# A change to a kernel

A Trainium2 kernel in Tile for eight cores. Each change is traced through the code before it is run; then its result is given, and at the end why.

## The inputs

From the reference program:

~~~python
kernel_name = 'mk_metaformer_d1_conv_nhwc256_r2_0e5ce5'
~~~

The reference program's inputs, by name, type and shape, before any split over the cores:

~~~text
x: bfloat16 [1, 192, 192, 128]
L0_conv_l_pair: bfloat16 [1, 192, 192, 128]
L0_conv_protein_pair: bfloat16 [1, 192, 192, 128]
L0_conv_inter_pair: bfloat16 [1, 192, 192, 128]
L0_conv_z_mask: bfloat16 [1, 192, 192]
L0_conv_ln_g: bfloat16 [128]
L0_conv_ln_b: bfloat16 [128]
L0_conv_lnc_g: bfloat16 [64]
L0_conv_lnc_b: bfloat16 [64]
L0_conv_Wg1: bfloat16 [128, 64]
L0_conv_bg1: bfloat16 [64]
L0_conv_Wg2: bfloat16 [128, 64]
L0_conv_bg2: bfloat16 [64]
L0_conv_Wg3: bfloat16 [128, 64]
L0_conv_bg3: bfloat16 [64]
L0_conv_W1: bfloat16 [128, 64]
L0_conv_b1: bfloat16 [64]
L0_conv_W2: bfloat16 [128, 64]
L0_conv_b2: bfloat16 [64]
L0_conv_W3: bfloat16 [128, 64]
L0_conv_b3: bfloat16 [64]
L0_conv_Wend: bfloat16 [128, 128]
L0_conv_bend: bfloat16 [128]
L0_conv_Wsum: bfloat16 [64, 128]
L0_conv_bsum: bfloat16 [128]
L0_ffn_Wr: bfloat16 [128, 8]
L0_ffn_br: bfloat16 [8]
L0_ffn_W1: bfloat16 [8, 128, 256]
L0_ffn_b1: bfloat16 [8, 256]
L0_ffn_W2: bfloat16 [8, 256, 128]
L0_ffn_b2: bfloat16 [8, 128]
L0_ffn_gamma: bfloat16 [128]
L0_ffn_beta: bfloat16 [128]
~~~

## The kernel

This version passes the check below. Parts that the changes do not touch are left out, as marked.

~~~python
import concourse.bass as bass
import concourse.tile as tile
from concourse import mybir
from concourse.libnrt import PhysicalAddress, logical_to_physical_core_id
from concourse.kernels.custom_comms.operand import get_peer_info
from concourse.masks import make_identity
A = mybir.ActivationFunctionType
ALU = mybir.AluOpType
AX = mybir.AxisListType
BF = mybir.dt.bfloat16
F32 = mybir.dt.float32
I32 = mybir.dt.int32
RG = [list(range(8))]
MAGIC = float(0x5F3759DF)
NTOK = 192 * 192
# ... lines 16 to 25 left out
def kernel(tc, ins, outs):
    nc = tc.nc
    V, S, P, T, SP = nc.vector, nc.scalar, nc.gpsimd, nc.tensor, nc.sync
# ... lines 29 to 33 left out
    ):
        wk = tc.sbuf_pool(name="work", bufs=2)
        wk_cm, wk = wk, wk.__enter__()
# ... lines 37 to 39 left out
            tile = staticmethod(lambda sh, dt, name, tag: smp.tile(sh, dt, name=name, tag=tag, bufs=2 if tag == "tr" else 1))
        class _St:
            tile = staticmethod(lambda sh, dt, name, tag: smp.tile(sh, dt, name=name, tag="st", bufs=1))
        trp, stp = _Tr, _St
        def mm(n=128, name="mm"):
            return mmp.tile([128, 2, 512], F32, name=name, tag="mm")
        ident = cst.tile([128, 128], BF, name="ident")
# ... lines 47 to 51 left out
        def load_row(v, u, nm):
            t = wk.tile([128, 2, 6, 128], BF, name=nm, tag="nat", bufs=4)
            SP.dma_start(
# ... lines 55 to 57 left out
        def load_col(v, u, nm, perm):
            t = wk.tile([96, 2, 8, 128], BF, name=nm, tag="nat", bufs=4)
            if perm:
                for hi in range(2):
                    SP.dma_start(out=t[:, hi], in_=v[:, 8 * u:8 * u + 8, :].rearrange(
                        "(a h b) k c -> h a b k c", h=2, b=4)[hi])
# ... lines 64 to 109 stand in the diff
        ind2 = cst.tile([128, 2], BF, name="ind2")
# ... lines 111 to 166 stand in the diff
            y = wk.tile([128, 64], F32, name="nwy", tag="nwy", bufs=2)[:, :n]
            t = wk.tile([128, 64], F32, name="nwt", tag="nwt", bufs=2)[:, :n]
            w = wk.tile([128, 64], F32, name="nww", tag="nww", bufs=2)[:, :n]
            return [
                lambda: S.activation(m2, m, A.Square),
                lambda: V.scalar_tensor_tensor(v, e2, eps, m2, ALU.add, ALU.subtract),
            ] + rsqrt_steps(v, y, t, w, dst, gain)
        def rsqrt_steps(v, y, t, w, dst, gain=1.0):
            return [
                lambda: V.tensor_scalar(t.bitcast(I32), v.bitcast(I32), 1, None, ALU.logical_shift_right),
                lambda: V.tensor_scalar(y.bitcast(I32), t.bitcast(I32), -1.0, MAGIC, ALU.mult, ALU.add),
                lambda: V.scalar_tensor_tensor(t, y, 1.0, y, ALU.mult, ALU.mult),
                lambda: V.tensor_tensor(t, t, v, ALU.mult),
                lambda: V.tensor_scalar(w, t, 0.375 * gain, -1.25 * gain, ALU.mult, ALU.add),
# ... lines 181 to 189 stand in the diff
                f()
        GX = (1.0 + 1e-5) ** -0.5
        EX = 1e-11 / (1.0 + 1e-5)
        def bcast(rs, h, name):
            bc = trp.tile([128, 768], BF, name=name, tag="bc")
            for a in range(6):
                T.transpose(bc[:, 128 * a:128 * a + 128], rs[:, h, a:a + 1].to_broadcast([128, 128]), ident[:])
            return bc
# ... lines 198 to 201 left out
        def gate(xs, gi, vi, dst):
            G = mm(name="G")
            W = mm(name="Vv")
            for j in range(2):
                for h in range(2):
                    c0 = 768 * h + 384 * j
                    T.matmul(G[64 * h:64 * h + 64, j, 0:384], wc[:, 64 * gi:64 * gi + 64], xs[:, c0:c0 + 384],
                             start=True, stop=True)
            for j in range(2):
                for h in range(2):
                    c0 = 768 * h + 384 * j
# ... lines 213 to 216 left out
            V.scalar_tensor_tensor(dst.rearrange("p (j n) -> p j n", j=2), W[:, :, 0:384], colb[:, vi:vi + 1],
                                   sg[:], ALU.add, ALU.mult)
            main_op()
        d_ab1 = big.tile([96, 2, 8, 192], BF, name="d_ab1", offset=0)
        d_ab2 = big.tile([96, 2, 8, 192], BF, name="d_ab2", offset=6144)
        d_pp = big.tile([96, 2, 8, 192], BF, name="d_pp", offset=12288)
        d_lp = big.tile([96, 2, 8, 192], BF, name="d_lp", offset=18432)
        recv = big.tile([128, 12, 192], BF, name="recv", offset=73728)
        ssum = big.tile([9, 8], F32, name="ssum", offset=96768)
        shared = [d_ab1, d_ab2, d_pp, d_lp, recv, ssum]
        with tc.collective(replica_groups=RG, shared_outs=[t[:] for t in shared], sems=7) as cc:
            sems = cc.sems
            xraw = big.tile([128, 6, 768], BF, name="xraw", offset=78336)
# ... lines 230 to 242 stand in the diff
            nats, raws, rss, xss, sts, items, later = {}, {}, {}, {}, {}, [], []
            def load(t, u):
                if t == 0:
                    return x_nat[u]
                if t == 3:
                    return load_row(ipv, u, f"ip_nat{u}")
                return load_col((lpv, ppv)[t - 1], u, f"nat{t}_{u}", t == 2)
            def stage_a(i):
                t, u, h = i // 6, i % 6 // 2, i % 2
# ... lines 252 to 270 stand in the diff
                if i >= 9 and i % 2:
                    P.tensor_tensor(sqs[i][:], raws[i], raws[i], ALU.mult)
                else:
                    V.tensor_tensor(sqs[i][:], raws[i], raws[i], ALU.mult)
                    main_op()
            def stage_st(i):
                t = i // 6
                if i % 6 == 0:
                    sts[t] = stp.tile([128, 36, 2], F32, name="st", tag="st")
                for a in range(6):
                    c = 6 * (i % 6) + a
                    T.matmul(sts[t][:, c, 0:1], raws[i][:, a * 128:(a + 1) * 128], inv[:], start=True, stop=True)
# ... lines 283 to 303 left out
            def send_units(dst, src, u, sem):
                n = 0
                for h in range(2):
                    n += cc.remote_dma_broadcast_einops(
                        dst[32 * u:32 * u + 32, h],
                        src[64 * h:64 * h + 64, u].rearrange("c (k n) -> c k n", k=4),
                        remote_sem=sem, rearrange="R (S c) k n -> S (R k) c n")
                return n
            tot = {1: 0, 2: 0, 0: 0}
            def g_ab1(u):
                ab1 = wk.tile([128, 768], BF, name="ab1", tag="ab1", bufs=2)
                gate(xss[0, u], 0, 1, ab1[:])
                def mask():
                    P.tensor_tensor(s_ab1[:, u], ab1[:], m_hc[:, u], ALU.mult)
                    tot[0] += send_units(d_ab1, s_ab1, u, sems[0])
                    if u == 2:
                        cc.wait_inc(sems[0], tot[0], acquire=[d_ab1[:]])
                later.append(mask)
            def g_ab2(u, hr):
# ... lines 323 to 339 left out
                def send():
# ... lines 341 to 346 left out
                    n = cc.remote_dma_broadcast_einops(d_ab2[:], s_ab2m[:], remote_sem=sems[1],
                                                       rearrange="R p h S f -> S p h R f")
                    cc.wait_inc(sems[1], n, acquire=[d_ab2[:]])
                if u == 2 and hr == 1:
                    later.append(send)
            def g_col(t, u):
                if u == 0:
                    s_g[t] = wk.tile([128, 3, 768], BF, name=f"s_c{t}", tag="s_gate", bufs=2)
                dst, sem = (d_lp, sems[3]) if t == 1 else (d_pp, sems[2])
                gate(xss[t, u], 0 if t == 1 else 2, 1 if t == 1 else 3, s_g[t][:, u])
                def send():
                    if t == 2:
                        tot[t] += send_units(dst, s_g[t], u, sem)
                    elif u == 2:
                        for h in range(2):
                            tot[t] += cc.remote_dma_broadcast_einops(
                                dst[:, h], s_g[t][64 * h:64 * h + 64].rearrange("c u (k n) -> c (u k) n", k=4),
                                remote_sem=sem, rearrange="R (S c) k n -> S (R k) c n")
                    if u == 2:
                        cc.wait_inc(sem, tot[t], acquire=[dst[:]])
# ... lines 367 to 371 left out
            def g_ip(u):
                gip = wk.tile([128, 768], BF, name="gip", tag="gip", bufs=2)
                gate(xss[3, u], 0, 1, gip[:])
                later.append(lambda: P.tensor_tensor(abip[:, u], abip[:, u], gip[:], ALU.mult))
            def g_e(b):
                E = mm(name="E")
                for j in range(2):
                    c0 = 768 * b + 384 * j
                    T.matmul(E[:, j, 0:384], wc[:, 384:512], xs_x[:, c0:c0 + 384], start=True, stop=True)
                S.activation(gm[:, b].rearrange("p (j n) -> p j n", j=2), E[:, :, 0:384], A.Sigmoid,
                             bias=colb[:, 6:7])
            def stage_c(t, u):
                if t == 0:
                    return [lambda: g_ab1(u), lambda: g_ab2(u, 0), lambda: g_ab2(u, 1)]
# ... lines 386 to 398 stand in the diff
                        f()
                    if items:
                        items.pop(0)()
                    elif idle and (0, 2) in xss and i > LAG + 8:
                        idle.pop(0)()
                    if 0 <= i - LAG < 24:
                        stage_b(i - LAG)
                    if i < 24:
                        stage_sq(i)
# ... lines 408 to 525 stand in the diff
                for a in range(6):
                    for h in range(2):
                        T.transpose(bc[64 * h:64 * h + 64, 128 * a:128 * a + 128],
# ... lines 529 to 571 stand in the diff
                    T.matmul(Xp[:, j, 0:384], ones[0:1, :], beta3[:].rearrange("o a b -> o (a b)"), start=True, stop=False)
                    for a in range(3):
                        q = 3 * j + a
                        T.matmul(Xp[:, j, 128 * a:128 * a + 128], x1[b][:].rearrange("p (t a) -> p a t", a=6)[:, q], ident[:],
                                 start=False, stop=a == 2)
                x1b[b] = wk.tile([128, 768], BF, name=f"x1b{b}", bufs=1)
                S.copy(x1b[b][:].rearrange("p (j n) -> p j n", j=2), Xp[:, :, 0:384])
            stot = cst.tile([9, 1], F32, name="stot")
            V.tensor_reduce(stot[:], ssum[:], AX.X, ALU.add)
            lg = stp.tile([128, 8], F32, name="lg", tag="st")
            T.matmul(lg[:], stot[:].to_broadcast([9, 128]), rmat[:], start=True, stop=True)
# ... lines 583 to 609 left out
            V.tensor_tensor(tw[:, 5:6], sm[:, 49:50], sm[:, 48:49], ALU.subtract)
            S.activation(tw[:, 6:7], tw[:, 5:6], A.Exp, scale=tw[:, 4:5])
            V.tensor_scalar(tw[:, 7:8], tw[:, 6:7], 1.0, None, ALU.add)
            V.reciprocal(tw[:, 2:3], tw[:, 7:8])
            V.tensor_tensor(tw[:, 3:4], tw[:, 6:7], tw[:, 2:3], ALU.mult)
# ... lines 615 to 618 left out
            for k, e in enumerate(es):
                V.tensor_copy(w1s[:, k], w1c[:].rearrange("p (e f) -> p e f", e=8)[:, bass.ds(e, 1), :].rearrange("p o f -> p (o f)"))
                V.tensor_copy(b1s[:, k], b1c[:].rearrange("p (e h) -> p e h", h=2)[:, bass.ds(e, 1), :].rearrange("p o f -> p (o f)"))
# ... lines 622 to 629 stand in the diff
            for k in range(2):
                V.tensor_scalar(wd2[:, k:k + 1], iot[:], idf[0:8, k:k + 1], tw[0:8, 2 + k:3 + k], ALU.is_equal, ALU.mult)
            wd = cst.tile([8, 1], BF, name="wd")
            V.tensor_tensor(wd[:], wd2[:, 0:1], wd2[:, 1:2], ALU.add)
# ... lines 634 to 669 left out
                v = wk.tile([128, 64], F32, name="nwv", tag="nwv", bufs=3)
# ... lines 671 to 682 left out
        with tc.collective(replica_groups=RG, shared_outs=[t[:] for t in alls], sems=6) as cc:
            gsem = cc.sems
            ov = out[:, :, :, :].rearrange("b (r v) s c -> (b r) (v s c)", v=24).rearrange(
                "r (w p n) -> w p r n", w=6, p=128)
            for arm in tc.SwitchCoreId([mybir.EngineType.Pool, mybir.EngineType.SP], n=128):
# ... lines 688 to 692 left out
                if r != 0:
                    dst = core(0)
                    mask = get_peer_info(arm.pa, dst).peer_dma_mask
                    for b in range(6):
                        cc.remote_dma(alls[b][:, r, :], ot[b][:], remote_sem=gsem[b], pid=dst.pnc,
                                      routing_id=dst.rid, dma_engine_mask=mask)
                else:
                    cc.wait_entry_barrier(synchronizes=[])
# ... lines 701 to 703 left out
                    for b in range(6):
                        cc.wait_inc(gsem[b], n, acquire=[alls[b][:]])
# ... lines 706 to 709 left out
~~~

## The check

Each version is built for the chip and then run in the instruction-level simulator with its race detector on. The run must end, and the outputs must be finite and agree with the reference within bounds. A version can fail by a data race, a semaphore race, a deadlock, NaN or inf, wrong values, a read of memory that it has not written, or a refusal by the build. The simulator fills memory that was never written with NaN and refuses most reads of bytes that still belong to an earlier tile. Tile gives a tile its slot at its first write; tiles of one tag take their slots in the order in which the code first writes them, while other ready work may be reordered; a deadlock over slots is found when the kernel is built.

## Change 1, to the kernel above

~~~diff
--- before.py
+++ after.py
@@ -64,46 +64,22 @@
                 return t
             SP.dma_start(out=t[:], in_=v[:, 8 * u:8 * u + 8, :].rearrange("(i p) k c -> p i k c", p=96))
             return t
+        ET = mybir.EngineType
         x_nat = [load_row(xv, u, f"x_nat{u}") for u in range(3)]
-        mrow = cst.tile([1, 24 * 192], BF, name="mrow")
-        SP.dma_start(out=mrow[:], in_=ins["L0_conv_z_mask"][:, :, :].rearrange("b r s -> b (r s)"))
-        mnat = cst.tile([24, 192], BF, name="mnat")
-        SP.dma_start(out=mnat[:], in_=ins["L0_conv_z_mask"][:, :, :].rearrange("b r s -> (b r) s"))
         wraw = big.tile([128, 512], BF, name="wraw", offset=53760)
         rows = cst.tile([1, 1408], BF, name="rows")
         offs = {}
         pos = 0
-        wnames = ["Wg1", "W1", "Wg2", "W2", "Wg3", "W3", "Wend"]
-        for n in wnames:
-            w = ins["L0_conv_" + n]
-            wd = w.shape[1]
-            S.dma_start(out=wraw[:, pos:pos + wd], in_=w[:, :])
-            pos += wd
-        pos = 0
-        for n in ["L0_conv_bg1", "L0_conv_b1", "L0_conv_bg2", "L0_conv_b2", "L0_conv_bg3", "L0_conv_b3",
-                  "L0_conv_bend", "L0_conv_ln_g", "L0_conv_ln_b", "L0_conv_lnc_g", "L0_conv_lnc_b",
-                  "L0_conv_bsum", "L0_ffn_gamma", "L0_ffn_beta", "L0_ffn_br"]:
-            b = ins[n]
-            wd = b.shape[0]
-            (P if "ln" in n or "bg" in n else S).dma_start(out=rows[:, pos:pos + wd], in_=b[:].unsqueeze(0))
+        for n in ["L0_conv_ln_g", "L0_conv_ln_b", "L0_conv_lnc_g", "L0_conv_lnc_b", "L0_conv_bg1", "L0_conv_b1",
+                  "L0_conv_bg2", "L0_conv_b2", "L0_conv_bg3", "L0_conv_b3", "L0_conv_bend", "L0_conv_bsum"]:
+            wd = ins[n].shape[0]
+            P.dma_start(out=rows[:, pos:pos + wd], in_=ins[n][:].unsqueeze(0))
             offs[n] = (pos, wd)
             pos += wd
         def row(n):
             o, w = offs[n]
             return rows[:, o:o + w]
-        m_hc = big.tile([128, 3, 768], BF, name="m_hc", offset=49152)
-        for h in range(2):
-            SP.dma_start(
-                out=m_hc[64 * h:64 * h + 64],
-                in_=ins["L0_conv_z_mask"][:, :, :].rearrange(
-                    "b (u h k) s -> h b u (k s)", u=3, h=2)[h].to_broadcast([64, 3, 768]))
-        wsraw = cst.tile([64, 128], BF, name="wsraw")
-        S.dma_start(out=wsraw[:], in_=ins["L0_conv_Wsum"][:, :])
-        cmat = cst.tile([128, 128], BF, name="cmat")
-        V.tensor_scalar(cmat[:], ident[:], 1.0 / 128, None, ALU.subtract)
-        cmat64 = cst.tile([64, 64], BF, name="cmat64")
-        V.tensor_scalar(cmat64[:], ident[0:64, 0:64], 1.0 / 64, None, ALU.subtract)
-        ones = cst.tile([8, 128], BF, name="ones")
+        ones = cst.tile([128, 128], BF, name="ones")
         V.memset(ones[:], 1.0)
         inv = cst.tile([128, 1], BF, name="inv")
         V.memset(inv[:], 1.0 / 128)
@@ -111,56 +87,88 @@
         V.memset(ind2[:], 0.0)
         V.memset(ind2[0:64, 0:1], 1.0 / 64)
         V.memset(ind2[64:128, 1:2], 1.0 / 64)
-        pc = stp.tile([128, 512], F32, name="pc", tag="st")
-        for j, n in enumerate(["L0_conv_ln_g", "L0_conv_ln_b"]):
-            T.matmul(pc[:, j:j + 1], row(n), ones[0:1, 0:1], start=True, stop=True)
-        for j, n in enumerate(["L0_conv_lnc_g", "L0_conv_lnc_b"]):
-            T.matmul(pc[0:64, 2 + j:3 + j], row(n), ones[0:1, 0:1], start=True, stop=True)
+        warm = cst.tile([128, 8], F32, name="warm")
+        S.activation(warm[:, 0:1], inv[:], A.Sigmoid)
+        cmat = cst.tile([128, 128], BF, name="cmat")
+        V.tensor_scalar(cmat[:], ident[:], 1.0 / 128, None, ALU.subtract)
+        cmat64 = cst.tile([64, 64], BF, name="cmat64")
+        V.tensor_scalar(cmat64[:], ident[0:64, 0:64], 1.0 / 64, None, ALU.subtract)
+        pwm = trp.tile([128, 1024], BF, name="pwm", tag="tr")
+        for k in range(16):
+            T.transpose(pwm[:, 128 * (k % 8):128 * (k % 8) + 128], ident[:], ident[:])
+        pos = 0
+        for n in ["Wg1", "W1", "Wg2", "W2", "Wg3", "W3", "Wend"]:
+            w = ins["L0_conv_" + n]
+            wd = w.shape[1]
+            S.dma_start(out=wraw[:, pos:pos + wd], in_=w[:, :])
+            pos += wd
+        mnat = cst.tile([24, 192], BF, name="mnat")
+        SP.dma_start(out=mnat[:], in_=ins["L0_conv_z_mask"][:, :, :].rearrange("b r s -> (b r) s"))
+        wsraw = cst.tile([64, 128], BF, name="wsraw")
+        SP.dma_start(out=wsraw[:], in_=ins["L0_conv_Wsum"][:, :])
+        m_hc = big.tile([128, 3, 768], BF, name="m_hc", offset=49152)
+        for h in range(2):
+            SP.dma_start(
+                out=m_hc[64 * h:64 * h + 64],
+                in_=ins["L0_conv_z_mask"][:, :, :].rearrange(
+                    "b (u h k) s -> h b u (k s)", u=3, h=2)[h].to_broadcast([64, 3, 768]))
         lncol = cst.tile([128, 4], F32, name="lncol")
-        V.tensor_copy(lncol[:, 0:2], pc[:, 0:2])
-        V.tensor_copy(lncol[0:64, 2:4], pc[0:64, 2:4])
         lnb = cst.tile([128, 2], BF, name="lnb")
-        V.tensor_copy(lnb[:, 0:1], pc[:, 1:2])
-        V.tensor_copy(lnb[0:64, 1:2], pc[0:64, 3:4])
         wscl = big.tile([128, 512], BF, name="wscl", offset=54784)
-        V.tensor_scalar(wscl[:], wraw[:], lncol[:, 0:1], None, ALU.mult)
-        pw = mm(name="pw")
-        T.matmul(pw[:, 0, :], cmat[:], wscl[:], start=True, stop=True)
         wc = cst.tile([128, 512], BF, name="wc")
-        S.copy(wc[:], pw[:, 0, :])
-        pb = stp.tile([128, 512], F32, name="pb", tag="st")
-        bn = ["L0_conv_bg1", "L0_conv_b1", "L0_conv_bg2", "L0_conv_b2", "L0_conv_bg3", "L0_conv_b3"]
-        for j, n in enumerate(bn):
+        colb = cst.tile([128, 8], F32, name="colb")
+        row2 = big.tile([1, 4, 128], BF, name="row2", offset=55808)
+        wss = cst.tile([64, 128], BF, name="wss")
+        wsc = cst.tile([128, 128], BF, name="wsc")
+        bsrow = cst.tile([1, 128], BF, name="bsrow")
+        mask2 = cst.tile([96, 2, 24], BF, name="mask2")
+        def prep_a():
+            pc = mm(name="pc")[:, 0, :]
+            for j, n in enumerate(["L0_conv_ln_g", "L0_conv_ln_b"]):
+                T.matmul(pc[:, j:j + 1], row(n), ones[0:1, 0:1], start=True, stop=True)
+            for j, n in enumerate(["L0_conv_lnc_g", "L0_conv_lnc_b"]):
+                T.matmul(pc[0:64, 2 + j:3 + j], row(n), ones[0:1, 0:1], start=True, stop=True)
+            V.tensor_copy(lncol[:, 0:2], pc[:, 0:2])
+            V.tensor_copy(lncol[0:64, 2:4], pc[0:64, 2:4])
+            V.tensor_copy(lnb[:, 0:1], pc[:, 1:2])
+            V.tensor_copy(lnb[0:64, 1:2], pc[0:64, 3:4])
+            V.tensor_scalar(wscl[:], wraw[:], lncol[:, 0:1], None, ALU.mult)
+            V.tensor_scalar(wss[:], wsraw[:], lncol[0:64, 2:3], None, ALU.mult)
+        def prep_b():
+            pw = mm(name="pw")
+            T.matmul(pw[:, 0, :], cmat[:], wscl[:], start=True, stop=True)
             for h in range(2):
-                o = pb[64 * h:64 * h + 64, j:j + 1]
-                T.matmul(o, wraw[:, 64 * j:64 * j + 64], lnb[:, 0:1], start=True, stop=False)
-                T.matmul(o, row(n), ones[0:1, 0:1], start=False, stop=True)
-        T.matmul(pb[:, 6:7], wraw[:, 384:512], lnb[:, 0:1], start=True, stop=False)
-        T.matmul(pb[:, 6:7], row("L0_conv_bend"), ones[0:1, 0:1], start=False, stop=True)
-        T.matmul(pb[:, 7:8], wsraw[:], lnb[0:64, 1:2], start=True, stop=False)
-        T.matmul(pb[:, 7:8], row("L0_conv_bsum"), ones[0:1, 0:1], start=False, stop=True)
-        colb = cst.tile([128, 8], F32, name="colb")
-        V.tensor_copy(colb[:], pb[:, 0:8])
-        pr = stp.tile([128, 512], F32, name="pr", tag="st")
-        o2 = offs["L0_conv_bg2"][0]
-        T.matmul(pr[0:1, 0:128], lnb[:, 0:1], wraw[:, 128:256], start=True, stop=False)
-        T.matmul(pr[0:1, 0:128], ones[0:1, 0:1], rows[:, o2:o2 + 128], start=False, stop=True)
-        row2 = big.tile([1, 4, 128], BF, name="row2", offset=55808)
-        for j in range(4):
-            V.tensor_copy(row2[:, j, :], pr[0:1, 0:128])
-        wss = cst.tile([64, 128], BF, name="wss")
-        V.tensor_scalar(wss[:], wsraw[:], lncol[0:64, 2:3], None, ALU.mult)
-        pws = stp.tile([128, 512], F32, name="pws", tag="st")
-        for h in range(2):
-            T.matmul(pws[64 * h:64 * h + 64, 0:128], cmat64[:], wss[:], start=True, stop=True)
-        wsc = cst.tile([128, 128], BF, name="wsc")
-        V.tensor_copy(wsc[:], pws[:, 0:128])
-        def var_of(m, e2, n, pt, eps):
-            m2 = wk.tile([128, 64], F32, name="nwm2", tag="nwm2", bufs=2)
-            S.activation(m2[:pt, :n], m, A.Square)
-            v = wk.tile([128, 64], F32, name="nwv", tag="nwv", bufs=3)
-            V.scalar_tensor_tensor(v[:pt, :n], e2, eps, m2[:pt, :n], ALU.add, ALU.subtract)
-            return v
+                T.matmul(pw[64 * h:64 * h + 64, 1, 0:128], cmat64[:], wss[:], start=True, stop=True)
+            V.tensor_copy(wc[:], pw[:, 0, :])
+            V.tensor_copy(wsc[:], pw[:, 1, 0:128])
+        def prep_c():
+            pm = mm(name="pb")
+            pb = pm[:, 0, :]
+            bn = ["L0_conv_bg1", "L0_conv_b1", "L0_conv_bg2", "L0_conv_b2", "L0_conv_bg3", "L0_conv_b3"]
+            for j, n in enumerate(bn):
+                for h in range(2):
+                    o = pb[64 * h:64 * h + 64, j:j + 1]
+                    T.matmul(o, wraw[:, 64 * j:64 * j + 64], lnb[:, 0:1], start=True, stop=False)
+                    T.matmul(o, row(n), ones[0:1, 0:1], start=False, stop=True)
+            T.matmul(pb[:, 6:7], wraw[:, 384:512], lnb[:, 0:1], start=True, stop=False)
+            T.matmul(pb[:, 6:7], row("L0_conv_bend"), ones[0:1, 0:1], start=False, stop=True)
+            pr = pm[:, 1, :]
+            o2 = offs["L0_conv_bg2"][0]
+            T.matmul(pr[0:1, 0:128], lnb[:, 0:1], wraw[:, 128:256], start=True, stop=False)
+            T.matmul(pr[0:1, 0:128], ones[0:1, 0:1], rows[:, o2:o2 + 128], start=False, stop=True)
+            o2 = offs["L0_conv_bsum"][0]
+            T.matmul(pr[0:1, 128:256], lnb[0:64, 1:2], wsraw[:], start=True, stop=False)
+            T.matmul(pr[0:1, 128:256], ones[0:1, 0:1], rows[:, o2:o2 + 128], start=False, stop=True)
+            V.tensor_copy(colb[:, 0:7], pb[:, 0:7])
+            V.tensor_copy(row2[:], pr[0:1, 0:128].unsqueeze(1).to_broadcast([1, 4, 128]))
+            V.tensor_copy(bsrow[:], pr[0:1, 128:256])
+        def prep_d():
+            pm = mm(name="pm")[:, 0, :]
+            mv = mnat[:].rearrange("r (m h) -> r h m", h=2)
+            for h in range(2):
+                T.matmul(pm[0:96, h * 24:h * 24 + 24], mv[:, h],
+                         ident[0:24, 0:24].rearrange("p (u h k) -> p h u k", u=3, h=2), start=True, stop=True)
+            V.tensor_copy(mask2[:], pm[0:96, 0:48].rearrange("p (h r) -> p h r", h=2))
         def newton_steps(m, e2, n, dst, eps, gain=1.0):
             m2 = wk.tile([128, 64], F32, name="nwm2", tag="nwm2", bufs=2)[:, :n]
             v = wk.tile([128, 64], F32, name="nwv", tag="nwv", bufs=3)[:, :n]
@@ -181,9 +189,14 @@
                 lambda: V.tensor_tensor(w, w, t, ALU.mult),
                 lambda: V.scalar_tensor_tensor(dst, w, 1.875 * gain, y, ALU.add, ALU.mult),
             ]
-        def newton(m, e2, n, pt, dst, eps, gain=1.0):
-            for f in newton_steps(m, e2, n, dst, eps, gain):
-                f()
+        def rstd_act(m, e2, n, dst, eps):
+            m2 = wk.tile([128, 64], F32, name="nwm2", tag="nwm2", bufs=2)[:, :n]
+            v = wk.tile([128, 64], F32, name="nwv", tag="nwv", bufs=3)[:, :n]
+            S.activation(m2, m, A.Square)
+            V.scalar_tensor_tensor(v, e2, eps, m2, ALU.add, ALU.subtract)
+            S.activation(m2, v, A.Sqrt)
+            with nc.allow_low_precision(reason="the factor is used in bf16"):
+                V.reciprocal(dst, m2)
         def rsqrt_of(v, n, pt, dst, gain=1.0):
             y, t, w = [wk.tile([128, 64], F32, name=k, tag=k, bufs=2)[:, :n] for k in ("nwy", "nwt", "nww")]
             for f in rsqrt_steps(v[:, :n], y, t, w, dst, gain):
@@ -230,13 +243,6 @@
             xs_x = big.tile([128, 24 * 192], BF, name="xs_x", offset=58368)
             s_ab1 = wk.tile([128, 3, 768], BF, name="s_ab1", tag="s_gate", bufs=2)
             s_ab2 = big.tile([96, 2, 8, 8, 24], BF, name="s_ab2", offset=24576)
-            pm = stp.tile([128, 512], F32, name="pm", tag="st")
-            mv = mnat[:].rearrange("r (m h) -> r h m", h=2)
-            for h in range(2):
-                T.matmul(pm[0:96, h * 24:h * 24 + 24], mv[:, h],
-                         ident[0:24, 0:24].rearrange("p (u h k) -> p h u k", u=3, h=2), start=True, stop=True)
-            mask2 = cst.tile([96, 2, 24], BF, name="mask2")
-            V.tensor_copy(mask2[:], pm[0:96, 0:48].rearrange("p (h r) -> p h r", h=2))
             abip = big.tile([128, 3, 768], BF, name="abip", offset=67584)
             gm = big.tile([128, 6, 768], BF, name="gm", offset=87552)
             s_g = {"ab1": s_ab1}
@@ -252,19 +258,21 @@
                 if h == 0:
                     nats[t, u] = load(t, u)
                 nat = nats[t, u]
-                tr = trp.tile([128, 768], BF, name="tr", tag="tr")
+                tr = trp.tile([128, 1024], BF, name="tr", tag="tr")
                 if t in (0, 3):
                     tiles, pt = [nat[:, h, a] for a in range(6)], 128
                 else:
                     tiles, pt = [nat[:, i2, 4 * h + k if t == 2 else 2 * k + h] for k in range(4) for i2 in range(2)], 96
                 for a, tl in enumerate(tiles):
                     T.transpose(tr[:, a * pt:(a + 1) * pt], tl, ident[:pt, :pt])
+                if i < LAG:
+                    T.transpose(tr[:, 768:896], ident[:], ident[:])
                 raw = xraw[:, 2 * u + h] if t == 0 else wk.tile([128, 768], BF, name="rawc", tag="rawc", bufs=12)[:]
                 raws[i] = raw
                 if pt == 128:
-                    S.copy(raw.rearrange("p (t a) -> p t a", a=6), tr[:].rearrange("p (a t) -> p t a", a=6))
+                    S.copy(raw.rearrange("p (t a) -> p t a", a=6), tr[:, 0:768].rearrange("p (a t) -> p t a", a=6))
                 else:
-                    S.copy(raw, tr[:])
+                    S.copy(raw, tr[:, 0:768])
             sqs = {}
             def stage_sq(i):
                 sqs[i] = wk.tile([128, 768], BF, name="sq", tag="sq", bufs=4)
@@ -386,13 +394,113 @@
                 if t == 3:
                     return [lambda: g_ip(u)]
                 return [lambda: g_col(t, u)]
+            def ffn_prep():
+                V.memset(wr_raw[:, 8:9], 1.0 / 128)
+                neg = cst.tile([128, 9], BF, name="neg")
+                V.memset(neg[:], 0.0)
+                V.memset(neg[:, 8:9], -1.0)
+                P.iota(tie[:], pattern=[[1, 8]], base=0, channel_multiplier=0, allow_small_or_imprecise_dtypes=True)
+                P.iota(iot[:], pattern=[[0, 1]], base=0, channel_multiplier=1, allow_small_or_imprecise_dtypes=True)
+                V.tensor_scalar(tie[:], tie[:], 2.0 ** -26, None, ALU.mult)
+                w2mean = cst.tile([128, 16], F32, name="w2mean")
+                V.tensor_reduce(w2mean[:], w2raw[:].rearrange("p e h d -> p (e h) d"), AX.X, ALU.add)
+                V.tensor_scalar(w2mean[:], w2mean[:], 1.0 / 128, None, ALU.mult)
+                P.tensor_tensor(w2c[:], w2raw[:].rearrange("p e h d -> p (e h) d"),
+                                w2mean[:].unsqueeze(2).to_broadcast([128, 16, 128]), ALU.subtract)
+                for q in range(2):
+                    pq = mm(name="pq")
+                    for j in range(2):
+                        T.matmul(pq[:, j, :], cmat[:],
+                                 w1raw[:].rearrange("p e f -> p (e f)")[:, 1024 * q + 512 * j:1024 * q + 512 * j + 512],
+                                 start=True, stop=True)
+                    S.copy(w1c[:, 1024 * q:1024 * q + 1024].rearrange("p (j n) -> p j n", j=2), pq[:])
+                b2m = cst.tile([8, 1], F32, name="b2m")
+                V.tensor_reduce(b2m[:], b2raw[:], AX.X, ALU.add)
+                V.tensor_scalar(b2m[:], b2m[:], 1.0 / 128, None, ALU.mult)
+                for j in range(3):
+                    V.tensor_scalar(b2c[:, j], b2raw[:], b2m[:, 0:1], None, ALU.subtract)
+                pw1 = stp.tile([128, 512], F32, name="pw1", tag="st")
+                T.matmul(pw1[:, 0:16], b1raw[:], ident[0:16, 0:16], start=True, stop=True)
+                T.matmul(pw1[0:9, 16:24], neg[:], wr_raw[:, 0:8], start=True, stop=False)
+                T.matmul(pw1[0:9, 16:24], ident[0:8, 0:9], ident[0:8, 0:8], start=False, stop=True)
+                T.matmul(pw1[:, 128:256], ones[0:1, :], rows2[:, 0:128], start=True, stop=True)
+                T.matmul(pw1[:, 256:264], ones[0:1, :], rows2[:, 256:264], start=True, stop=True)
+                for b in range(6):
+                    for a in range(6):
+                        T.matmul(pw1[:, 300 + 6 * b + a:301 + 6 * b + a],
+                                 mrow[:, 768 * b + 128 * a:768 * b + 128 * a + 128], ones[0:1, 0:1], start=True, stop=True)
+                V.tensor_copy(b1c[:], pw1[:, 0:16])
+                V.tensor_scalar(rmat[:], pw1[0:9, 16:24], 1.0 / NTOK, None, ALU.mult)
+                V.tensor_copy(gammaB[:], pw1[:, 128:256])
+                V.tensor_copy(brB[:], pw1[:, 256:264])
+                V.tensor_copy(mtok[:].rearrange("p b a -> p (b a)"), pw1[:, 300:336])
+                V.tensor_copy(beta3[:], rows2[:, 128:256].unsqueeze(1).to_broadcast([1, 3, 128]))
+            w1raw = big.tile([128, 8, 256], BF, name="w1raw", offset=24576)
+            SP.dma_start(out=w1raw[:], in_=ins["L0_ffn_W1"][:, :, :].rearrange("e d f -> d e f"))
+            w2raw = big.tile([128, 8, 2, 128], BF, name="w2raw", offset=28672)
+            SP.dma_start(out=w2raw[:], in_=ins["L0_ffn_W2"][:, :, :].rearrange("e (h f) d -> f e h d", h=2))
+            b1raw = cst.tile([16, 128], BF, name="b1raw")
+            SP.dma_start(out=b1raw[:], in_=ins["L0_ffn_b1"][:, :].rearrange("e (h f) -> (e h) f", h=2))
+            b2raw = cst.tile([8, 128], BF, name="b2raw")
+            SP.dma_start(out=b2raw[:], in_=ins["L0_ffn_b2"][:, :])
+            wr_raw = cst.tile([128, 9], BF, name="wr_raw")
+            SP.dma_start(out=wr_raw[:, 0:8], in_=ins["L0_ffn_Wr"][:, :])
+            rows2 = cst.tile([1, 264], BF, name="rows2")
+            SP.dma_start(out=rows2[:, 0:128], in_=ins["L0_ffn_gamma"][:].unsqueeze(0))
+            SP.dma_start(out=rows2[:, 128:256], in_=ins["L0_ffn_beta"][:].unsqueeze(0))
+            SP.dma_start(out=rows2[:, 256:264], in_=ins["L0_ffn_br"][:].unsqueeze(0))
+            mrow = cst.tile([1, 24 * 192], BF, name="mrow")
+            SP.dma_start(out=mrow[:], in_=ins["L0_conv_z_mask"][:, :, :].rearrange("b r s -> b (r s)"))
+            w1c = big.tile([128, 8 * 256], BF, name="w1c", offset=105472)
+            w2c = big.tile([128, 16, 128], BF, name="w2c", offset=109568)
+            tie = cst.tile([128, 8], F32, name="tie")
+            iot = cst.tile([8, 1], F32, name="iot")
+            b2c = cst.tile([8, 3, 128], BF, name="b2c")
+            b1c = cst.tile([128, 16], F32, name="b1c")
+            rmat = cst.tile([9, 8], F32, name="rmat")
+            gammaB = cst.tile([128, 128], BF, name="gammaB")
+            brB = cst.tile([128, 8], F32, name="brB")
+            beta3 = cst.tile([1, 3, 128], BF, name="beta3")
+            mtok = cst.tile([128, 6, 6], BF, name="mtok")
+            e_ab2 = big.tile([96, 2, 16, 96], BF, name="e_ab2", offset=36864)
+            blk = big.tile([96, 2, 8, 192], BF, name="blk", offset=43008)
+            def einsum():
+                for hi in range(2):
+                    for cg in range(2):
+                        B = mm(name="B")
+                        for cq in range(4):
+                            c = 4 * cg + cq
+                            o = B[0:96, cq // 2, (cq % 2) * 192:(cq % 2) * 192 + 192]
+                            for hk in range(2):
+                                T.matmul(o, e_ab2[:, hk, 2 * c + hi], d_lp[:, hk, c], start=hk == 0, stop=False)
+                            for hk in range(2):
+                                T.matmul(o, d_pp[:, hk, c, 96 * hi:96 * hi + 96], d_ab1[:, hk, c],
+                                         start=False, stop=hk == 1)
+                        dst = blk[:, hi, 4 * cg:4 * cg + 4].rearrange("p (j c) n -> p j (c n)", j=2)
+                        if cg == 0:
+                            S.copy(dst, B[0:96, :, 0:384])
+                        else:
+                            V.tensor_copy(dst, B[0:96, :, 0:384])
+                    n = cc.remote_dma_broadcast_einops(recv[64 * hi:64 * hi + 64], blk[:, hi], remote_sem=sems[4 + hi],
+                                                       rearrange="R (S i) c j -> S (R c) i j")
+                for hi in range(2):
+                    cc.wait_inc(sems[4 + hi], n, acquire=[recv[64 * hi:64 * hi + 64]])
+            def region_rest():
+                for h in range(2):
+                    P.tensor_copy(e_ab2[:, h].rearrange("p f (q m) -> p f q m", q=8),
+                                  d_ab2[:, h].rearrange("p q (f m) -> p f q m", f=16))
+                ffn_prep()
+                einsum()
+                S.activation(warm[:, 1:2], warm[:, 0:1], A.Sqrt)
             idle = [lambda u=u: g_ab3(u) for u in range(3)] + [lambda b=b: g_e(b) for b in range(6)]
             LAG = 11
-            ET = mybir.EngineType
+            prep = {3: prep_a, 5: prep_b, 7: prep_c, 9: prep_d}
             with tc.manual_schedule(engines={ET.PE, ET.Activation, ET.DVE, ET.Pool}):
                 i = 0
                 while i < 24 + LAG or items or idle or later or queue:
                     now, later = later, []
+                    if i in prep:
+                        prep[i]()
                     if i < 24:
                         stage_a(i)
                     for f in now:
@@ -408,118 +516,29 @@
                     if 0 <= i - 2 < 24:
                         stage_st(i - 2)
                     i += 1
-            e_ab2 = big.tile([96, 2, 16, 96], BF, name="e_ab2", offset=36864)
-            for h in range(2):
-                P.tensor_copy(e_ab2[:, h].rearrange("p f (q m) -> p f q m", q=8),
-                              d_ab2[:, h].rearrange("p q (f m) -> p f q m", f=16))
-            blk = big.tile([96, 2, 8, 192], BF, name="blk", offset=43008)
-            for hi in range(2):
-                for cg in range(2):
-                    B = mm(name="B")
-                    for cq in range(4):
-                        c = 4 * cg + cq
-                        o = B[0:96, cq // 2, (cq % 2) * 192:(cq % 2) * 192 + 192]
-                        first = True
-                        for hk in range(2):
-                            l1 = d_pp[:, hk, c, 96 * hi:96 * hi + 96]
-                            T.matmul(o, l1, d_ab1[:, hk, c], start=first, stop=False)
-                            first = False
-                        for hk in range(2):
-                            l2 = e_ab2[:, hk, 2 * c + hi]
-                            T.matmul(o, l2, d_lp[:, hk, c], start=False, stop=hk == 1)
-                    if cg == 0:
-                        S.copy(blk[:, hi, 4 * cg:4 * cg + 4].rearrange("p (j c) n -> p j (c n)", j=2),
-                               B[0:96, :, 0:384])
-                    else:
-                        V.tensor_copy(blk[:, hi, 4 * cg:4 * cg + 4].rearrange("p (j c) n -> p j (c n)", j=2),
-                                      B[0:96, :, 0:384])
-                n = cc.remote_dma_broadcast_einops(recv[64 * hi:64 * hi + 64], blk[:, hi], remote_sem=sems[4 + hi],
-                                                   rearrange="R (S i) c j -> S (R c) i j")
-            for hi in range(2):
-                cc.wait_inc(sems[4 + hi], n, acquire=[recv[:]])
-            pmt = stp.tile([128, 512], F32, name="pmt", tag="st")
-            for b in range(6):
-                for a in range(6):
-                    T.matmul(pmt[:, 6 * b + a:6 * b + a + 1], mrow[:, 768 * b + 128 * a:768 * b + 128 * a + 128],
-                             ones[0:1, 0:1], start=True, stop=True)
-            mtok = cst.tile([128, 6, 6], BF, name="mtok")
-            V.tensor_copy(mtok[:].rearrange("p b a -> p (b a)"), pmt[:, 0:36])
-            w1raw = big.tile([128, 8, 256], BF, name="w1raw", offset=97280)
-            SP.dma_start(out=w1raw[:], in_=ins["L0_ffn_W1"][:, :, :].rearrange("e d f -> d e f"))
-            w2raw = big.tile([128, 8, 2, 128], BF, name="w2raw", offset=101376)
-            SP.dma_start(out=w2raw[:], in_=ins["L0_ffn_W2"][:, :, :].rearrange("e (h f) d -> f e h d", h=2))
-            b1raw = cst.tile([16, 128], BF, name="b1raw")
-            SP.dma_start(out=b1raw[:], in_=ins["L0_ffn_b1"][:, :].rearrange("e (h f) -> (e h) f", h=2))
-            b2raw = cst.tile([8, 128], BF, name="b2raw")
-            SP.dma_start(out=b2raw[:], in_=ins["L0_ffn_b2"][:, :])
-            wr_raw = cst.tile([128, 9], BF, name="wr_raw")
-            SP.dma_start(out=wr_raw[:, 0:8], in_=ins["L0_ffn_Wr"][:, :])
-            V.memset(wr_raw[:, 8:9], 1.0 / 128)
-            neg = cst.tile([128, 9], BF, name="neg")
-            V.memset(neg[:], 0.0)
-            V.memset(neg[:, 8:9], -1.0)
-            tie = cst.tile([128, 8], F32, name="tie")
-            P.iota(tie[:], pattern=[[1, 8]], base=0, channel_multiplier=0, allow_small_or_imprecise_dtypes=True)
-            V.tensor_scalar(tie[:], tie[:], 2.0 ** -26, None, ALU.mult)
-            w1c = big.tile([128, 8 * 256], BF, name="w1c", offset=105472)
-            for q in range(2):
-                pq = mm(name="pq")
-                for j in range(2):
-                    T.matmul(pq[:, j, :], cmat[:], w1raw[:].rearrange("p e f -> p (e f)")[:, 1024 * q + 512 * j:1024 * q + 512 * j + 512],
-                             start=True, stop=True)
-                S.copy(w1c[:, 1024 * q:1024 * q + 1024].rearrange("p (j n) -> p j n", j=2), pq[:])
-            w2mean = cst.tile([128, 16], F32, name="w2mean")
-            V.tensor_reduce(w2mean[:], w2raw[:].rearrange("p e h d -> p (e h) d"), AX.X, ALU.add)
-            V.tensor_scalar(w2mean[:], w2mean[:], 1.0 / 128, None, ALU.mult)
-            w2c = big.tile([128, 16, 128], BF, name="w2c", offset=109568)
-            P.tensor_tensor(w2c[:], w2raw[:].rearrange("p e h d -> p (e h) d"),
-                            w2mean[:].unsqueeze(2).to_broadcast([128, 16, 128]), ALU.subtract)
-            b2m = cst.tile([8, 1], F32, name="b2m")
-            V.tensor_reduce(b2m[:], b2raw[:], AX.X, ALU.add)
-            V.tensor_scalar(b2m[:], b2m[:], 1.0 / 128, None, ALU.mult)
-            b2c = cst.tile([8, 3, 128], BF, name="b2c")
-            for j in range(3):
-                V.tensor_scalar(b2c[:, j], b2raw[:], b2m[:, 0:1], None, ALU.subtract)
-            pw1 = stp.tile([128, 512], F32, name="pw1", tag="st")
-            T.matmul(pw1[:, 0:16], b1raw[:], ident[0:16, 0:16], start=True, stop=True)
-            T.matmul(pw1[0:9, 16:24], neg[:], wr_raw[:, 0:8], start=True, stop=False)
-            T.matmul(pw1[0:9, 16:24], ident[0:8, 0:9], ident[0:8, 0:8], start=False, stop=True)
-            T.matmul(pw1[:, 128:256], ones[0:1, :], row("L0_ffn_gamma"), start=True, stop=True)
-            T.matmul(pw1[:, 256:264], ones[0:1, :], row("L0_ffn_br"), start=True, stop=True)
-            b1c = cst.tile([128, 16], F32, name="b1c")
-            V.tensor_copy(b1c[:], pw1[:, 0:16])
-            rmat = cst.tile([9, 8], F32, name="rmat")
-            V.tensor_scalar(rmat[:], pw1[0:9, 16:24], 1.0 / NTOK, None, ALU.mult)
-            gammaB = cst.tile([128, 128], BF, name="gammaB")
-            V.tensor_copy(gammaB[:], pw1[:, 128:256])
-            brB = cst.tile([128, 8], F32, name="brB")
-            V.tensor_copy(brB[:], pw1[:, 256:264])
-            beta3 = cst.tile([1, 3, 128], BF, name="beta3")
-            for j in range(3):
-                V.tensor_copy(beta3[:, j], row("L0_ffn_beta"))
+                region_rest()
             wk_cm.__exit__(None, None, None)
             wk_cm = tc.sbuf_pool(name="work2", bufs=2, reuse_waits="tile")
             wk = wk_cm.__enter__()
-            pbr = stp.tile([128, 512], F32, name="pbr", tag="st")
-            o2 = offs["L0_conv_bsum"][0]
-            T.matmul(pbr[0:1, 0:128], lnb[0:64, 1:2], wsraw[:], start=True, stop=False)
-            T.matmul(pbr[0:1, 0:128], ones[0:1, 0:1], rows[:, o2:o2 + 128], start=False, stop=True)
-            bsrow = cst.tile([1, 128], BF, name="bsrow")
-            V.tensor_copy(bsrow[:], pbr[0:1, 0:128])
             x1, xs1, x1b = [None] * 6, [None] * 6, [None] * 6
-            lgt = stp.tile([128, 512], F32, name="lgt", tag="lgt")
-            for u in range(3):
+            lgt = stp.tile([128, 512], F32, name="lgt", tag="st")
+            tl = {}
+            def t_stat(u):
                 Bs = wk.tile([128, 768], BF, name="Bs", tag="Bs", bufs=3)
-                V.tensor_tensor(Bs[:], recv[:, 4 * u:4 * u + 4].rearrange("p i j -> p (i j)"), abip[:, u], ALU.add)
+                (V if u == 0 else P).tensor_tensor(
+                    Bs[:], recv[:, 4 * u:4 * u + 4].rearrange("p i j -> p (i j)"), abip[:, u], ALU.add)
                 Bq = wk.tile([128, 768], BF, name="Bq", tag="sq", bufs=3)
                 S.activation(Bq[:], Bs[:], A.Square)
                 st = trp.tile([128, 2, 6, 2], F32, name="stb", tag="tr")
                 for a in range(6):
                     T.matmul(st[:, 0, a, :], Bs[:, 128 * a:128 * a + 128], ind2[:], start=True, stop=True)
                     T.matmul(st[:, 1, a, :], Bq[:, 128 * a:128 * a + 128], ind2[:], start=True, stop=True)
+                tl[u] = Bs, st
+            def t_norm(u):
+                Bs, st = tl[u]
                 rb = wk.tile([128, 6, 2], F32, name="rb", tag="rb", bufs=2)
-                newton(st[:, 0].rearrange("p a h -> p (a h)"), st[:, 1].rearrange("p a h -> p (a h)"), 12, 128,
-                       rb[:].rearrange("p a h -> p (a h)"), 1e-5)
+                rstd_act(st[:, 0].rearrange("p a h -> p (a h)"), st[:, 1].rearrange("p a h -> p (a h)"), 12,
+                         rb[:].rearrange("p a h -> p (a h)"), 1e-5)
                 rbm = wk.tile([128, 6, 2], BF, name="rbm", tag="rbm", bufs=2)
                 V.tensor_tensor(rbm[:], rb[:], mtok[:, 2 * u:2 * u + 2].rearrange("p h a -> p a h"), ALU.mult)
                 bc = trp.tile([128, 768], BF, name="bcb", tag="bc")
@@ -529,43 +548,72 @@
                                     rbm[:, a, h:h + 1].to_broadcast([128, 64]), ident[:])
                 Bn = wk.tile([128, 768], BF, name="Bn", tag="Bn", bufs=2)
                 V.tensor_tensor(Bn[:], Bs[:], bc[:], ALU.mult)
-                st2 = trp.tile([128, 2, 6, 2], F32, name="st2", tag="tr")
+                tl[u] = Bn
+            def t_res(u, h):
+                b = 2 * u + h
+                hs = slice(64 * h, 64 * h + 64)
+                Bn = tl[u]
+                P2 = mm(name="P2")
+                for j in range(2):
+                    c0 = 768 * b + 384 * j
+                    T.matmul(P2[:, j, 0:384], wsc[hs], Bn[hs, 384 * j:384 * j + 384], start=True, stop=False)
+                    T.matmul(P2[:, j, 0:384], bsrow[:], mrow[:, c0:c0 + 384], start=False, stop=True)
+                tmp = wk.tile([128, 768], BF, name="tmp", tag="tmp", bufs=3)
+                if h == 0:
+                    t1 = wk.tile([128, 768], BF, name="t1", tag="t1", bufs=2)
+                    S.copy(t1[:].rearrange("p (j n) -> p j n", j=2), P2[:, :, 0:384])
+                    V.tensor_tensor(tmp[:], t1[:], gm[:, b], ALU.mult)
+                else:
+                    V.tensor_tensor(tmp[:].rearrange("p (j n) -> p j n", j=2), P2[:, :, 0:384],
+                                    gm[:, b].rearrange("p (j n) -> p j n", j=2), ALU.mult)
+                x1[b] = wk.tile([128, 768], BF, name=f"x1_{b}", bufs=1)
+                V.tensor_tensor(x1[b][:], tmp[:], xraw[:, b], ALU.add)
+                sq1 = wk.tile([128, 768], BF, name="sq1", tag="sq", bufs=3)
+                S.activation(sq1[:], x1[b][:], A.Square)
+                tl[u, h] = sq1
+            def t_st2(u):
+                st2 = trp.tile([128, 12, 2], F32, name="st2", tag="tr")
                 for h in range(2):
                     b = 2 * u + h
-                    hs = slice(64 * h, 64 * h + 64)
-                    P2 = mm(name="P2")
-                    for j in range(2):
-                        c0 = 768 * b + 384 * j
-                        T.matmul(P2[:, j, 0:384], wsc[hs], Bn[hs, 384 * j:384 * j + 384], start=True, stop=False)
-                        T.matmul(P2[:, j, 0:384], bsrow[:], mrow[:, c0:c0 + 384], start=False, stop=True)
-                    t1 = wk.tile([128, 768], BF, name="t1", tag="t1", bufs=3)
-                    S.copy(t1[:].rearrange("p (j n) -> p j n", j=2), P2[:, :, 0:384])
-                    tmp = wk.tile([128, 768], BF, name="tmp", tag="tmp", bufs=2)
-                    V.tensor_tensor(tmp[:], t1[:], gm[:, b], ALU.mult)
-                    x1[b] = wk.tile([128, 768], BF, name=f"x1_{b}", bufs=1)
-                    V.tensor_tensor(x1[b][:], tmp[:], xraw[:, b], ALU.add)
-                    sq1 = wk.tile([128, 768], BF, name="sq1", tag="sq", bufs=3)
-                    S.activation(sq1[:], x1[b][:], A.Square)
                     for a in range(6):
-                        T.matmul(st2[:, h, a, 0:1], x1[b][:, 128 * a:128 * a + 128], inv[:], start=True, stop=True)
-                        T.matmul(st2[:, h, a, 1:2], sq1[:, 128 * a:128 * a + 128], inv[:], start=True, stop=True)
+                        T.matmul(st2[:, 6 * h + a, 0:1], x1[b][:, 128 * a:128 * a + 128], inv[:], start=True, stop=True)
+                        T.matmul(st2[:, 6 * h + a, 1:2], tl[u, h][:, 128 * a:128 * a + 128], inv[:], start=True, stop=True)
                 r1 = wk.tile([128, 2, 6], BF, name="r1", tag="rs", bufs=3)
-                newton(st2[:].rearrange("p h a s -> p (h a) s")[:, :, 0], st2[:].rearrange("p h a s -> p (h a) s")[:, :, 1], 12, 128,
-                       r1[:].rearrange("p h a -> p (h a)"), 1e-5)
+                rstd_act(st2[:, :, 0], st2[:, :, 1], 12, r1[:].rearrange("p h a -> p (h a)"), 1e-5)
+                tl["r", u] = r1
+            def t_xs(u):
                 for h in range(2):
                     b = 2 * u + h
-                    bc1 = bcast(r1, h, "bc1")
+                    bc1 = bcast(tl["r", u], h, "bc1")
                     xs1[b] = wk.tile([128, 768], BF, name=f"xs1_{b}", bufs=1)
                     V.tensor_tensor(xs1[b][:], x1[b][:], bc1[:], ALU.mult)
                     for j in range(2):
                         T.matmul(lgt[0:9, 0:384], wr_raw[:], xs1[b][:, 384 * j:384 * j + 384],
                                  start=b == 0 and j == 0, stop=b == 5 and j == 1)
+            with tc.manual_schedule(engines={ET.PE, ET.Activation, ET.DVE, ET.Pool}):
+                t_stat(0)
+                t_stat(1)
+                t_norm(0)
+                t_res(0, 0)
+                t_res(0, 1)
+                t_stat(2)
+                t_norm(1)
+                t_st2(0)
+                t_res(1, 0)
+                t_res(1, 1)
+                t_xs(0)
+                t_norm(2)
+                t_st2(1)
+                t_res(2, 0)
+                t_res(2, 1)
+                t_xs(1)
+                t_st2(2)
+                t_xs(2)
             lsum = cst.tile([9, 1], F32, name="lsum")
             V.tensor_reduce(lsum[:], lgt[0:9, 0:384], AX.X, ALU.add)
             n = cc.remote_dma_broadcast_einops(ssum[:], lsum[:], remote_sem=sems[6], repeat="R p c -> S p (R c)")
             cc.wait_inc(sems[6], n, acquire=[ssum[:]])
-            warm = cst.tile([9, 1], F32, name="warm")
-            S.activation(warm[:], lsum[:], A.Exp, scale=0.0)
+            S.activation(warm[0:9, 2:3], lsum[:], A.Exp, scale=0.0)
             for b in range(6):
                 Xp = mm(name="Xp")
                 for j in range(2):
@@ -622,8 +670,6 @@
             for k, e in enumerate(es):
                 V.tensor_scalar(w2s[:, k], w2c[:].rearrange("p (e h) d -> p e (h d)", h=2)[:, bass.ds(e, 1), :].rearrange("p o f -> p (o f)"),
                                 tw[:, 2 + k:3 + k], None, ALU.mult)
-            iot = cst.tile([8, 1], F32, name="iot")
-            P.iota(iot[:], pattern=[[0, 1]], base=0, channel_multiplier=1, allow_small_or_imprecise_dtypes=True)
             idf = cst.tile([128, 2], F32, name="idf")
             V.tensor_copy(idf[:], idx[:, 0:2])
             wd2 = cst.tile([8, 2], F32, name="wd2")
~~~

### Trace

1. Hunks in the diff's order.
 - Setup: `mrow`, the FFN rows and the prep matmuls move. `ones` grows to [128,128]. `warm` and `pwm` (tag "tr") are new.
 - `prep_a` to `prep_d`: PSUM tag "mm" replaces "st". They write `lncol`, `lnb`, `wscl`, `wss`, `wc`, `wsc`, `colb`, `row2`, `bsrow`, `mask2`.
 - `newton` and `var_of` go; `rstd_act` arrives with `A.Sqrt`.
 - `pm`/`mask2` leave the region head.
 - `stage_a`: `tr` becomes [128,1024], with a filler transpose for `i < LAG`.
 - Before the main loop: `ffn_prep`, the FFN loads, `w1raw` at 24576, `w2raw` at 28672, `einsum`, `region_rest`; `prep` is called inside the loop.
 - Tail: `t_stat` to `t_xs` under a manual schedule; `lgt` takes tag "st".
 - `warm` and `iot` at the end are moved.

2. Rows. The list has 12 names: four LN rows, six gate rows, `bend`, `bsum`. `rows` is [1,1408]. The FFN rows now live in `rows2`: 128+128+8 = 264 columns, its exact width. `row("L0_ffn_gamma")` no longer resolves, but `ffn_prep` reads `rows2[:, 0:128]` and `rows2[:, 256:264]`, and `beta3` takes 128:256. The printed uses close.

3. `pwm`. Sixteen transposes go to column 128*(k%8), the last being 896:1024. 1024 bf16 elements are 2048 bytes, one bank. Nothing reads `pwm`, so its release depends only on PE. `tr` has the same size; tiles fill 6*128 or 8*96 = 768 columns and the filler 768:896. The copies read `tr[:, 0:768]`, all written.

4. Prep values. Is each written before its reader? The loop calls `prep_a` at i=3, `prep_b` at 5, `prep_c` at 7 and `prep_d` at 9. `stage_b(i - LAG)` first runs at i=11, with `LAG = 11`. `wc`, `colb[:, 0:7]`, `row2` and `mask2` therefore precede the gates. `colb[:, 7:8]` is now unwritten; its old content was the `bsum` column, and printed readers use `vi` up to 3 and `6:7`. `lnb` column 1 is written on partitions 0:64 only and read as `lnb[0:64, 1:2]`.

5. Accumulation in `prep_c` and `einsum`. The Trainium skill's PSUM page says that `first_mm` clears the bits of the whole bank on the written quadrants, so two groups open at once in one bank and quadrant, each with its own start, would lose a sum. In `pb` each pair start/stop closes before the next start; `pr` is in the other bank of the tile. In `einsum`, output `o` gets hk 0,1 of the `e_ab2` term, then hk 0,1 of `d_pp`, ending with `stop=hk == 1`, before the next `cq` starts. No partial sum is cleared.

6. `einsum` semaphores. Each `hi` sends into `recv[64*hi:64*hi+64]` on `sems[4 + hi]`; both waits use the same-shaped count `n`. The acquire narrows from `recv[:]` to the half that arrives. `t_stat` reads all 128 partitions and so depends on both acquires. That closes.

7. `rstd_act`. `m2 = m²`, `v = e2 + eps - m2`, then Sqrt and reciprocal. Only `e2` is a PSUM input of the Vector instruction. The `m2` rewrite follows its read through `v`. The bf16 output is inside `allow_low_precision`. For ordinary activations the variance dominates, and eps covers zero tokens.

8. Tail slots. Tag "tr" has two slots. Writes come as stb0, stb1, stb2, st2_0, st2_1, st2_2. `t_norm(0)` reads stb0 before `t_stat(2)`; `t_norm(1)` reads stb1 before `t_st2(0)`; `t_norm(2)` reads stb2 before `t_st2(1)`; st2_0 is done before st2_2.
 Tag "sq" has three: Bq0, Bq1, sq00, sq01, Bq2, sq10, sq11, sq20, sq21. sq10 needs one of sq00, sq01 and Bq2, whose reads in `t_st2(0)` and `t_stat(2)` all stand before `t_res(1, 0)`. sq21 needs sq10 or sq11, read in `t_st2(1)`. No cycle.
 For `lgt`, the lambda of `_St` ignores the tag argument and always passes `tag="st"`, so that edit changes nothing. `pw1` has its last readers in `ffn_prep`, before `t_xs(0)`.

9. Fixed offsets. `d_ab1` holds 2*8*192*2 = 6144 bytes and the next tile has offset 6144, so offsets are bytes per partition.
 `s_ab2 = big.tile([96, 2, 8, 8, 24], ..., offset=24576)` takes 2*8*8*24*2 = 6144 bytes: 24576 to 30720. The new `w1raw` takes 8*256*2 = 4096 bytes: 24576 to 28672. `w2raw` takes 28672 to 32768. Both overlap `s_ab2`. The old places 97280 and 101376 began after `ssum` (96768 to 96800) and overlapped no printed tile.

10. Does time separate them? `SP.dma_start(out=w1raw[:], ...)` and the `w2raw` load stand in straight code before `with tc.manual_schedule`. Their sources are kernel inputs, so no data dependency delays them. SP is not in the set `{ET.PE, ET.Activation, ET.DVE, ET.Pool}`. The lines that fill `s_ab2` are left out (around `g_ab2`). By name it belongs to `g_ab2`, run through `stage_c(0, u)` in the loop, with the send of `s_ab2m` after u=2, hr=1.
 The first reads of `w1raw` and `w2raw` are in `ffn_prep`: `T.matmul(pq[:, j, :], cmat[:], w1raw...)` and `V.tensor_reduce(w2mean[:], w2raw...)`. `region_rest()` calls it after the while loop.

11. Who owns bytes 24576 on? A tile gets its space at its first write, so the earlier `big.tile` call for `s_ab2` reserves nothing. The weight loads are written first and ready from the start. They keep the bytes until their readers in `ffn_prep` finish. The loop's write to `s_ab2` then waits for that release.
 Those readers are on PE, DVE and Pool, whose order is fixed by the manual schedule with `ffn_prep` after the gates. `d_ab2`, from which `region_rest` fills `e_ab2` for `einsum`, and the loop's own `later.append(send)` also need `s_ab2`. The write waits for readers queued behind it: a cycle over slots.

12. Could it open? If the scheduler let `s_ab2` take the space first, the SP loads would wait for its release and the order would be sound, since SP is free to be ordered. Nothing printed holds the loads back, and they are ready long before the first gate at i=11. If the overlap were merely permitted, `ffn_prep` would read bytes that `s_ab2` had overwritten. Only the first reading passes.

13. Other new places. `P.tensor_tensor` on `recv` and `abip` uses SBUF only, as GpSimd requires. `e_ab2` (36864) and `blk` (43008 to 49152) end at `m_hc`. `warm[:, 0:1]` is written by the early Sigmoid before the Sqrt reads it.

14. Weighing. Values, PSUM groups, semaphores and tail slots close. The one fault is the placing of `w1raw`/`w2raw` over `s_ab2`, with loads ahead of the loop and readers after it. The expected first failure is a slot deadlock found at build; a stale read comes second. The left-out fill of `s_ab2` and the scheduler's choice leave some room for a pass.

Verdict before the run: it deadlocks (chance of passing: 33 in 100).

### Result

The version deadlocked.

~~~text
concourse.bass_interp.DeadlockException: Deadlock detected!
Tile s_ab2_201 (needed by I-711, InstTensorTensor from kernel.py::343) is waiting for a slot of tag 'offset=24576 bytes=6144 bufs=1 align_bytes=32' of pool 'big' (bufs=1); live tiles on the bytes of that tag's free slots: w1raw_204, w2raw_206.
Tile bc_768 (needed by I-769, InstMatmult from kernel.py::209) is waiting for a slot of tag 'bc' (without tag= or offset=, a tile's tag is its name) of pool 'small' (bufs=1); all of that tag's slots are held by bc_715.
If the tiles on a line above must be live at the same time, raise bufs= for their tag or give some of them another tag.
If tiles on the same bytes must be live at the same time, give one of them other bytes, for example with offset= or a larger ring window.
Core 0, ins I-712, InstTensorScalarPtr from kernel.py::184 deadlocked waiting for instruction I-711, InstTensorTensor from kernel.py::343 to start in instruction I-712
Core 0, ins I-713, InstTensorTensor from kernel.py::343 deadlocked waiting for instruction I-711, InstTensorTensor from kernel.py::343 to start in instruction I-713
Core 0, ins I-713, InstTensorTensor from kernel.py::343 deadlocked waiting for instruction I-712, InstTensorScalarPtr from kernel.py::184 to start in instruction I-713
Core 0, ins I-714, InstTensorScalarPtr from kernel.py::185 deadlocked waiting for instruction I-712, InstTensorScalarPtr from kernel.py::184 to complete in instruction I-714
Core 0, ins I-714, InstTensorScalarPtr from kernel.py::185 deadlocked waiting for instruction I-713, InstTensorTensor from kernel.py::343 to start in instruction I-714
Core 0, ins I-722, InstTensorTensor from kernel.py::308 deadlocked waiting for instruction I-714, InstTensorScalarPtr from kernel.py::185 to start in instruction I-722
Core 0, ins I-723, InstTensorScalarPtr from kernel.py::186 deadlocked waiting for instruction I-712, InstTensorScalarPtr from kernel.py::184 to complete in instruction I-723
[cut]
~~~

## Trying a fix

Step 11 found this: I-711 needs s_ab2_201 at bytes 24576 to 30720, held by w1raw_204 and w2raw_206. The repair must put the two loads' first writes after s_ab2's last use; moving both behind the loop, before `region_rest()`, keeps the chosen offsets.

~~~diff
--- before.py
+++ after.py
@@ -436,8 +436,4 @@
                 V.tensor_copy(mtok[:].rearrange("p b a -> p (b a)"), pw1[:, 300:336])
                 V.tensor_copy(beta3[:], rows2[:, 128:256].unsqueeze(1).to_broadcast([1, 3, 128]))
-            w1raw = big.tile([128, 8, 256], BF, name="w1raw", offset=24576)
-            SP.dma_start(out=w1raw[:], in_=ins["L0_ffn_W1"][:, :, :].rearrange("e d f -> d e f"))
-            w2raw = big.tile([128, 8, 2, 128], BF, name="w2raw", offset=28672)
-            SP.dma_start(out=w2raw[:], in_=ins["L0_ffn_W2"][:, :, :].rearrange("e (h f) d -> f e h d", h=2))
             b1raw = cst.tile([16, 128], BF, name="b1raw")
             SP.dma_start(out=b1raw[:], in_=ins["L0_ffn_b1"][:, :].rearrange("e (h f) -> (e h) f", h=2))
@@ -517,4 +513,8 @@
                         stage_st(i - 2)
                     i += 1
+                w1raw = big.tile([128, 8, 256], BF, name="w1raw", offset=24576)
+                SP.dma_start(out=w1raw[:], in_=ins["L0_ffn_W1"][:, :, :].rearrange("e d f -> d e f"))
+                w2raw = big.tile([128, 8, 2, 128], BF, name="w2raw", offset=28672)
+                SP.dma_start(out=w2raw[:], in_=ins["L0_ffn_W2"][:, :, :].rearrange("e (h f) d -> f e h d", h=2))
                 region_rest()
             wk_cm.__exit__(None, None, None)
~~~

Tile orders first writes on overlapping offsets by program order, so s_ab2 comes first and the loads wait for its last use, which lies in the loop; the readers in ffn_prep come later still. No space is added. The bc_768 line should vanish as a consequence. What remains is a fault hidden behind the build error, in the left-out uses of ones or the rebuilt tail. Chance of passing: 77 in 100.

The patched version passed the check.

The run confirms the new order of first writes and shows no second fault; the patched version was not run on a chip. The patch cures the fault and keeps the new offsets, but gives up the place of the two loads ahead of the loop: they now wait for the last use of `s_ab2`. The forecast's "its last use, which lies in the loop" is likely, but rests on left-out lines. Its "must" holds only if the offsets are kept: as the message says, giving one of the tiles other bytes is another way. No other printed place needs mending.

## Why change 1 failed

The deciding rule is Tile's: of tiles placed by offset that overlap, the first writes keep program order, and each waits for the last use of the tiles written earlier on its bytes. It is settled from the tools' source, and the message agrees. Before the change the two loads stood after the loop, at offsets 97280 and 101376, clear of `s_ab2`, so both their place and their bytes kept them out of its way.

On a chip. The build stops while the instructions are being ordered, so no program exists and nothing reaches a chip.

The trace in hindsight. Steps 9 to 11 hold and decided it: the overlap of bytes, the loads ahead of the loop, the readers behind it. Step 10 inferred from left-out lines that `s_ab2` is filled in the loop; the message confirms that a tensor-tensor instruction needs the tile, and the patched version passes with the loads placed behind the loop.

The doubt of step 12 was not open: first writes on overlapping bytes keep program order, so the scheduler could not let `s_ab2` go first, however early or late the loads were ready. Step 12 also places the first gate at i=11, which is the pass of the first `stage_b`. In that pass `items.pop(0)()` stands before `stage_b`, so the first gate likely comes in a later one. The verdict does not turn on it.

To carry over. When a load is hoisted ahead of a manually scheduled loop onto fixed bytes that a tile written inside the loop also uses, check which tile is written first in program order and whether its last reader stands behind the other tile's write, by an engine's fixed order or through data.
